# Graph message-passing layer, selective-scan block and mixture-of-experts feed-forward network

A Trainium2 kernel in raw Bass, and a series of changes to it. Each change is traced through the code, then its result is given.

The batch of 16 is split in two halves of 64 partitions each, so that G = 8 groups hold two images apiece, and a prologue computes the graph layer into res. Every engine then runs its own program: TensorE, ScalarE, VectorE and GpSimd loop over the groups, and one TensorE body projects group i + 2, sums the scan of group i and runs the expert matmuls of group i - 1. All matmul results lie in one PSUM tensor P of eight banks, six of which the code names BB, XD, XA, XB, XC and YS, and which it reuses for several purposes. Counting semaphores order the engines: a producer raises one with then_inc, and a consumer awaits a count that grows with the group g through wait_ge or since.

## The inputs

The reference program's inputs, by name, type and shape:

~~~text
x: float32 [16, 64, 16, 16]
L0_conv_W1: float32 [64, 64]
L0_conv_b1: float32 [64]
L0_conv_Wl: float32 [9, 256, 128]
L0_conv_bl: float32 [9, 128]
L0_conv_Wr: float32 [9, 256, 128]
L0_conv_Wf: float32 [128, 256]
L0_conv_bf: float32 [256]
L0_conv_W2: float32 [64, 64]
L0_conv_b2: float32 [64]
L1_attn_W_in: float32 [64, 256]
L1_attn_b_in: float32 [256]
L1_attn_W_conv: float32 [128, 128]
L1_attn_b_conv: float32 [128]
L1_attn_A_log: float32 [128, 16]
L1_attn_W_bc: float32 [128, 32]
L1_attn_b_bc: float32 [32]
L1_attn_W_dt: float32 [128, 128]
L1_attn_b_dt: float32 [128]
L1_attn_W_out: float32 [128, 64]
L1_attn_b_out: float32 [64]
L1_ffn_Wr: float32 [64, 8]
L1_ffn_br: float32 [8]
L1_ffn_ln_g: float32 [8, 64]
L1_ffn_ln_b: float32 [8, 64]
L1_ffn_W1: float32 [8, 64, 256]
L1_ffn_b1: float32 [8, 256]
L1_ffn_W2: float32 [8, 256, 64]
L1_ffn_b2: float32 [8, 64]
~~~

## The kernel

This version passes the check below. Parts that the changes do not touch are left out, as marked.

~~~python
import concourse.bass as bass
from concourse import mybir
from contextlib import ExitStack
B, D, HW = 16, 64, 256
HALF = B // 2
G = HALF
T = 2 * HW
HID, NODES, NE = 128, 64, 9
NODE = {"A": (0, 32), "B": (32, 48), "C": (48, 64)}
EDGES = [("A", "B"), ("B", "A"), ("A", "C"), ("C", "A"), ("B", "C"), ("C", "B"), ("A", "A"), ("B", "B"), ("C", "C")]
INNER, ST = 128, 16
BLK = INNER // ST
NBLK = INNER // BLK
SLOTS = NBLK // 2
CHUNKS = 4
BY_PE = (8, 9, 10, 11, 12, 13, 14, 15)
EXP, FH = 8, 256
KC = FH // 128
NROWS = EXP * KC + NE + 2 + 1 + 1 + 1 + EXP + 1 + EXP + EXP
EPS = 1e-5
R, _at = {}, 0
for _name, _n in (("b1", EXP * KC), ("bl", NE), ("b_in", 2), ("b_conv", 1), ("b_dt", 1),
# ... lines 23 to 26 left out
SEMS = """ld_x0 ld_x1 ld_rows ld_wgn ld_wr ld_wl ld_wf ld_wssm ld_ffn ld_dup
# ... lines 28 to 38 left out
def rep(ap, axis, n):
    v = ap.unsqueeze(axis)
    return v.broadcast_to([*v.shape[:axis], n, *v.shape[axis + 1:]])
def build(nc, x, cW1, cb1, Wl, bl, Wr, Wf, bf, cW2, cb2, W_in, b_in, W_conv, b_conv, A_log, W_bc, b_bc,
          W_dt, b_dt, W_out, b_out, fWr, fbr, ln_g, ln_b, W1, b1, W2, b2, out):
    fp32, f32r = mybir.dt.float32, mybir.dt.float32r
    ALU = mybir.AluOpType
    ACT = mybir.ActivationFunctionType
    AX = mybir.AxisListType.X
    dt_dram = nc.dram_tensor("dt_scratch", (2, BLK, NBLK, T), fp32, kind="Internal").ap()
    u_dram = nc.dram_tensor("u_scratch", (2, BLK, NBLK, T), fp32, kind="Internal").ap()
    ctx = ExitStack()
    with ctx:
        def sb(name, shape, dt=fp32):
            return ctx.enter_context(nc.sbuf_tensor(name, shape, dt))
        S = {n: ctx.enter_context(nc.semaphore(n)) for n in SEMS}
        def since(eng, name, count):
            if count <= 0:
                return
            eng.wait_ge(S[name], count)
        def so_far(g, ahead):
            return min(g + ahead, G)
# ... lines 61 to 79 left out
        rank = sb("rank", [128, 4, EXP])
        selD = sb("selD", [128, len(BY_PE), 128], f32r)
        D2 = sb("D2", [128, T], f32r)
        epst = sb("epst", [128, 1])
        eps2t = sb("eps2t", [128, 1])
        onet = sb("onet", [128, 1])
        cols = sb("cols", [128, NROWS])
        bbc = sb("bbc", [2, ST])
        bbx = sb("bbx", [2, ST, BLK])
        bbcol = sb("bbcol", [128, 2])
        Wins = sb("Wins", [128, 2 * INNER])
        WmT2 = sb("WmT2", [128, 2, 64])
        Wzs = sb("Wzs", [128, 2, 128])
        Wgs = sb("Wgs", [128, 2, 128])
        bz = sb("bz", [128, 1])
        Als = sb("Als", [128, ST])
        Aneg = sb("Aneg", [128, NBLK])
        Aexp = sb("Aexp", [128, NBLK])
        Wbcs = sb("Wbcs", [128, 2 * ST])
        Wrep = sb("Wrep", [128, 2, ST, BLK])
        Wdts = sb("Wdts", [128, INNER])
        Wouts = sb("Wouts", [128, D])
        Wrt = sb("Wrt", [128, 2, EXP])
        brs = sb("brs", [128, EXP])
        W1H = sb("W1H", [128, EXP, FH], f32r)
        W1L = sb("W1L", [128, EXP, FH], f32r)
# ... lines 106 to 119 left out
        RING = 8
# ... lines 121 to 137 left out
        def within(buf, at, shape):
            n = 1
            for d in shape:
                n *= d
            names = "abcd"[:len(shape)]
            view = buf[:, at:at + n]
            if len(shape) > 1:
                view = view.rearrange("p (" + " ".join(names) + ") -> p " + " ".join(names), **dict(zip(names[1:], shape[1:])))
            return view, at + n
# ... lines 147 to 163 left out
        cb1s, at = within(buf1, at, [NODES])
        cW1bd, at = within(buf1, at, [2 * NODES])
        rows, at = within(buf1[0:NROWS], at, [128])
        assert at <= NBLK * T
        P = ctx.enter_context(nc.psum_tensor("P", [128, 8, 512], fp32))
        BB = 2
        XD, XA, XB, XC, YS = 3, 4, 5, 6, 7
        v = nc.vector
        a_ = nc.scalar
        pe = nc.tensor
        gp = nc.gpsimd
        chances = P[:, XC, 64:64 + 4 * EXP].rearrange("p (c e) -> p c e", e=EXP)
        def gbank(g):
            return XC if g < 2 else XB
        def node_edges(t):
            return [i for i, (_, d) in enumerate(EDGES) if d == t]
        xv = x.rearrange("(h b) d l w -> h d b (l w)", h=2)
        ov = out.rearrange("(h b) d l w -> h d b (l w)", h=2)
        block = ctx.enter_context(nc.Block())
        def step_out(eng, g, p):
            eng.wait_ge(S["dt"], g + 1)
            eng.dma_start(dt_dram[p].rearrange("e j t -> j e t"), dts[:, p, :]).then_inc(S["dt_out"], 16)
            eng.wait_ge(S["u"], g + 1)
            eng.dma_start(u_dram[p].rearrange("e j t -> j e t"), u[:, :]).then_inc(S["u_out"], 16)
        def loads(c, g):
            return 16 * (g if c == 0 else g + 1)
# ... lines 190 to 207 left out
        def sp_out(sp_, g, p):
            sp_.wait_ge(S["acc"], EXP * (g + 1))
            for h in range(2):
                sp_.dma_start(ov[h, :, g:g + 1, :], acc[64 * h:64 * h + 64, p:p + 1, :]).then_inc(S["out_sem"], 16)
        @block.sync
        def _(sp_):
# ... lines 214 to 227 left out
            def row(name, ap, off=0):
                sp_.dma_start(rows[R[name] + off:R[name] + off + ap.shape[0], 0:ap.shape[-1]], ap).then_inc(S["ld_rows"], 16)
            row("b1", b1.rearrange("e (k f) -> (e k) f", f=128))
            row("bl", bl)
            sp_.dma_start(rows[R["b_in"]:R["b_in"] + 1, :], b_in[0:INNER].unsqueeze(0)).then_inc(S["ld_rows"], 16)
            sp_.dma_start(rows[R["b_in"] + 1:R["b_in"] + 2, :].rearrange("p (q c e) -> p q c e", q=4, c=4),
                          b_in[INNER:2 * INNER].rearrange("(c q e) -> q c e", c=4, q=4).unsqueeze(0)).then_inc(S["ld_rows"], 16)
            row("b_conv", b_conv.unsqueeze(0))
            row("b_dt", b_dt.unsqueeze(0))
# ... lines 237 to 258 left out
        def step_input(eng, by, g, p):
            eng.wait_ge(S["sp_ln"], g + 1)
            eng.wait_ge(S["sp_relu"], g + 1)
            since(eng, "dt_out", 16 * (g - 1))
            since(eng, "dlo", g - 1)
            by.tensor_tensor(dts[:, p, :], rl[:, :], sp[:, :], ALU.add).then_inc(S["dt"], 1)
            eng.wait_ge(S["dt"], g + 1)
            by.tensor_tensor(u[:, :], dts[:, p, :], xc[:, p, :], ALU.mult).then_inc(S["u"], 1)
        def pool_restart(eng, g, c):
            if 4 * c not in BY_PE:
                since(eng, f"dt_in{c}", loads(c, g))
            gp.memset(av[:, 4 * c:4 * c + 4, :].rearrange("p m (h f) -> p m h f", h=2)[:, :, :, 0:1], 0.0).then_inc(S["col0"], 1)
        def pool_slot(eng, g, p, n):
            eng.wait_ge(S["scan"], SLOTS * g + n + 1)
            if n == 0:
                eng.wait_ge(S["cs"], g + 1)
            at = (SLOTS * g + n) % RING
            gp.tensor_tensor(hs[:, at, :, :], hs[:, at, :, :],
                             rep(Cs[:, p, :], 1, 2), ALU.mult).then_inc(S["cm"], 1)
        def pool_acc(eng, g, p, e):
            eng.wait_ge(S["me"], EXP * g + e + 1)
            if e == 0:
                since(eng, "out_sem", 32 * g)
                prev = t1[:, p, :]
            else:
                eng.wait_ge(S["acc"], EXP * g + e)
                prev = acc[:, p, :]
            gp.tensor_tensor(acc[:, p, :], prev, mes[:, e % 4, :], ALU.add).then_inc(S["acc"], 1)
        def pool_dlo(eng, g):
            eng.wait_ge(S["dhi"], g + 1)
            gp.tensor_tensor(D2[0:64, :], dts[64:128, g % 2, :], D2[64:128, :], ALU.subtract).then_inc(S["dlo"], 1)
        def pool_x2(eng, g):
            eng.wait_ge(S["xn2"], 2 * (g + 1))
            eng.wait_ge(S["xh2"], 2 * (g + 1))
            eng.wait_ge(S["cm"], min(SLOTS * (g + 1) + 2, SLOTS * G))
            since(eng, "acc", EXP * g)
            gp.tensor_tensor(X2[64:128, :], xnt2[:, :], X2[0:64, :], ALU.subtract).then_inc(S["xl2"], 1)
# ... lines 296 to 309 left out
            gp.tensor_tensor(vv[:, :, :, 1, :], w4, vv[:, :, :, 0, :], ALU.subtract).then_inc(S["vlo"], 1)
        @block.gpsimd
        def _(eng):
            gp.memset(cW1bd[:, :], 0.0).then_inc(S["k_cw1"], 1)
            gp.memset(ident[:, :], 0.0).then_inc(S["k_zero"], 1)
            gp.memset(avg_m[:, :], 0.0).then_inc(S["k_zero"], 1)
            gp.memset(cW2bd[:, :], 0.0).then_inc(S["k_zero"], 1)
            gp.memset(Wrt[:, :, :], 0.0).then_inc(S["k_zero"], 1)
            gp.memset(pair_m[:, :], 0.5).then_inc(S["k_zero"], 1)
            gp.memset(gsel[:, :], 1.0).then_inc(S["k_zero"], 1)
            gp.memset(selWf[:, :, :, :], 0.0).then_inc(S["k_zero"], 1)
            gp.memset(selS[:, :, :], 0.0).then_inc(S["k_zero"], 1)
            gp.memset(Wzs[:, :, :], 0.0).then_inc(S["k_zero"], 1)
            gp.memset(Wgs[:, :, :], 0.0).then_inc(S["k_zero"], 1)
            eng.wait_ge(S["k_zero"], 10)
            for h in range(2):
                gp.memset(avg_m[64 * h:64 * h + 64, 64 * h:64 * h + 64], 1.0 / D).then_inc(S["k_misc"], 1)
            eng.wait_ge(S["k_misc"], 2)
            gp.affine_select(out=ident[:, :], in_=ident[:, :], compare_op=ALU.not_equal, fill=1.0, base=0,
                             pattern=[[-1, 128]], channel_multiplier=1).then_inc(S["k_ident"], 1)
            pv = pair_m[:, :].rearrange("p (a b) -> p a b", b=2)
            gp.affine_select(out=pv, in_=pv, compare_op=ALU.is_ge, fill=0.0, base=0,
                             pattern=[[-2, 64], [0, 2]], channel_multiplier=1).then_inc(S["k_sel"], 1)
            gp.affine_select(out=gsel[:, :], in_=gsel[:, :], compare_op=ALU.is_ge, fill=0.0, base=0,
                             pattern=[[-BLK, NBLK]], channel_multiplier=1).then_inc(S["k_sel"], 1)
            gp.affine_select(out=selWf[:, :, :, :], in_=selWf[:, :, :, :], compare_op=ALU.not_equal, fill=1.0, base=0,
                             pattern=[[-1, EXP], [-2 * EXP, 2], [0, 64]], channel_multiplier=1).then_inc(S["k_sel"], 1)
# ... lines 337 to 339 left out
            gp.affine_select(out=gsel[:, :], in_=gsel[:, :], compare_op=ALU.is_ge, fill=0.0, base=BLK - 1,
                             pattern=[[BLK, NBLK]], channel_multiplier=-1).then_inc(S["k_sel"], 1)
            gp.affine_select(out=selWf[:, :, :, :], in_=selWf[:, :, :, :], compare_op=ALU.not_equal, fill=1.0, base=-EXP,
                             pattern=[[-1, EXP], [-2 * EXP, 2], [0, 64]], channel_multiplier=1).then_inc(S["k_sel"], 1)
# ... lines 344 to 374 left out
            pool_dlo(eng, 0)
            def body(i, p, nxt, nxt2, prev):
                q = 1 - p
                def weighted(lo):
                    if prev is not None:
                        for e in range(lo, lo + 2):
                            pool_acc(eng, prev, q, e)
# ... lines 382 to 418 left out
            for e in range(EXP):
                pool_acc(eng, G - 1, 1, e)
        def act_lnA1(eng, g, bank=XD):
            eng.wait_ge(S["cen1"], g + 1)
            since(eng, "var1", g)
            a_.activation(sq[:, :], P[:, bank, 0:HW], ACT.Square).then_inc(S["sq1"], 1)
        def act_lnA2(eng, g, bank=XD):
            eng.wait_ge(S["var1"], g + 1)
            since(eng, "xn1", g)
            a_.activation(rs[:, :], P[:, bank, HW:T], ACT.Ln, bias=epst[:, 0:1]).then_inc(S["ln1"], 1)
            eng.wait_ge(S["ln1"], g + 1)
            a_.activation(rs[:, :], rs[:, :], ACT.Exp, scale=-0.5).then_inc(S["rs1"], 1)
        def act_siluz(eng, g):
            eng.wait_ge(S["z_mm"], g + 1)
            since(eng, "c_rep_mm", g - 1)
            since(eng, "b_mm", g - 1)
            since(eng, "u", g - 1)
            a_.activation(xc[:, g % 2, :], P[:, XA, :], ACT.Silu, bias=bz[:, 0:1]).then_inc(S["xc"], 1)
        def act_silug(eng, g):
            eng.wait_ge(S["g_mm"], g + 1)
            since(eng, "yg", g - 2)
            a_.activation(sg[:, g % 3, :], P[:, gbank(g), :], ACT.Silu, bias=cols[:, R["b_in"] + 1:R["b_in"] + 2]).then_inc(S["sg"], 1)
        def act_abs(eng, g):
            eng.wait_ge(S["dtz_mm"], g + 1)
            since(eng, "dt", g)
            a_.activation(sp[:, :], P[:, XA, :], ACT.Abs, bias=cols[:, R["b_dt"]:R["b_dt"] + 1]).then_inc(S["sp_abs"], 1)
        def act_softplus(eng, g):
            eng.wait_ge(S["sp_abs"], g + 1)
            a_.activation(sp[:, :], sp[:, :], ACT.Exp, scale=-1.0).then_inc(S["sp_exp"], 1)
            eng.wait_ge(S["sp_exp"], g + 1)
            a_.activation(sp[:, :], sp[:, :], ACT.Ln, bias=onet[:, 0:1]).then_inc(S["sp_ln"], 1)
        def act_c(eng, g, p, bank=XC):
            eng.wait_ge(S["c_rep_mm"], g + 1)
            since(eng, "cm", SLOTS * (g - 1))
            a_.activation(Cs[:, p, :], P[:, bank, :], ACT.Identity, bias=bbcol[:, 1:2]).then_inc(S["cs"], 1)
        def act_dhi(eng, g):
            eng.wait_ge(S["dt"], g + 1)
            since(eng, "dt_pe", len(BY_PE) * g)
            a_.activation(D2[64:128, :], dts[64:128, g % 2, :], ACT.Copy).then_inc(S["dhi"], 1)
        def act_decay(eng, g, *blocks):
            for m in blocks:
                steps = av[:, m, :].rearrange("p (h f) -> p h f", h=2)[:, :, 1:HW]
                if m in BY_PE:
                    eng.wait_ge(S["dt_pe"], len(BY_PE) * g + BY_PE.index(m) + 1)
                    since(eng, "scan", SLOTS * (g - 1) + m // 2 + 1)
                    dt_of = P[:, (YS, XA)[m % 2], :].rearrange("p (h f) -> p h f", h=2)[:, :, 1:HW]
                elif g == 0 and m < 4:
                    eng.wait_ge(S["pdt"], m + 1)
                    dt_of = P[:, (YS, XB)[m % 2], :].rearrange("p (h f) -> p h f", h=2)[:, :, 1:HW]
                else:
                    if m % 4 == 0:
                        eng.wait_ge(S[f"dt_in{m // 4}"], loads(m // 4, g))
                    dt_of = steps
                a_.activation(steps, dt_of, ACT.Exp, scale=Aneg[:, m:m + 1]).then_inc(S["aexp"], 1)
        def act_lnF1(eng, g):
            eng.wait_ge(S["cen2"], g + 1)
            since(eng, "var2", g)
            a_.activation(sq2[:, :], P[:, XB, 0:HW], ACT.Square).then_inc(S["sq2"], 1)
        def act_rs2(eng, g):
            a_.activation(rs2[:, :], P[:, XB, HW:T], ACT.Ln, bias=epst[:, 0:1]).then_inc(S["ln2"], 1)
        def act_rq(eng, g):
            a_.activation(rqs[:, :], P[:, XB, HW:T], ACT.Ln, scale=1.0 + EPS, bias=eps2t[:, 0:1]).then_inc(S["lnq"], 1)
        def act_rs2_exp(eng, g):
            eng.wait_ge(S["ln2"], g + 1)
            a_.activation(rs2[:, :], rs2[:, :], ACT.Exp, scale=-0.5).then_inc(S["rs2"], 1)
        def act_rq_exp(eng, g):
            eng.wait_ge(S["lnq"], g + 1)
            a_.activation(rqs[:, :], rqs[:, :], ACT.Exp, scale=-0.5).then_inc(S["rq"], 1)
# ... lines 487 to 501 left out
        def act_router(eng, g):
            eng.wait_ge(S["dd"], g + 1)
            a_.activation(chances, rt[:, 1], ACT.Exp).then_inc(S["ex"], 1)
        def act_wt(eng, g):
            eng.wait_ge(S["wtr"], 2 * (g + 1))
            since(eng, "wb_mm", EXP * g)
            a_.activation(wT[:, :], P[0:32, XD, 0:HW], ACT.Copy).then_inc(S["wtc"], 1)
        def act_wb(eng, g, r):
            eng.wait_ge(S["wb_mm"], EXP * g + 2 * r + 2)
            if r == 0:
                since(eng, "me", EXP * g)
            a_.activation(wbs[:, 2 * r:2 * r + 2, :].rearrange("p e f -> p (e f)"), P[:, YS, :], ACT.Copy).then_inc(S["wb"], 1)
        def act_gelu(eng, g, p):
            for r in (2 * p, 2 * p + 1):
                eng.wait_ge(S["f1"], EXP * KC * g + r + 1)
                since(eng, "f2", EXP * KC * g + max(r - 3, 0))
                a_.activation(hb[:, r % 4, :], P[:, (XA, XB)[r % 2], :], ACT.Gelu, bias=b1c[:, r:r + 1]).then_inc(S["gl"], 1)
        @block.scalar
        def _(eng):
# ... lines 521 to 589 left out
            a_.preload_act_table_set("natural_log_exp_and_others")
            act_abs(eng, 0)
            act_softplus(eng, 0)
            eng.wait_ge(S["b_mm"], 1)
            a_.activation(B0, P[:, BB, :], ACT.Identity, bias=bbcol[:, 0:1]).then_inc(S["b0"], 1)
            act_lnA1(eng, 1)
            act_decay(eng, 0, 0, 1)
            act_c(eng, 0, 0, XA)
            act_lnA2(eng, 1)
            act_decay(eng, 0, 2, 3)
            act_dhi(eng, 0)
            a_.preload_act_table_set("silu_and_others")
            act_siluz(eng, 1)
            act_silug(eng, 0)
            act_silug(eng, 1)
            a_.preload_act_table_set("natural_log_exp_and_others")
            act_decay(eng, 0, 4, 5)
            act_abs(eng, 1)
            act_softplus(eng, 1)
            for i in range(G):
                body(i, i % 2, i + 1 if i + 1 < G else None, i + 2 if i + 2 < G else None, i - 1 if i > 0 else None)
            act_lnF1(eng, G - 1)
            act_lnF2(eng, G - 1)
            act_router(eng, G - 1)
            a_.preload_act_table_set("gelu_and_others")
            for n in range(EXP):
# ... lines 616 to 621 left out
        MIXED = (XA, XB, 0, 1)
        def dve_slot(eng, g, n):
# ... lines 624 to 636 left out
            eng.wait_ge(S["bm"], SLOTS * g + n + 1)
            eng.wait_ge(S["aexp"], NBLK * g + 2 * n + 2)
            if n % 2 == 0:
                eng.wait_ge(S["col0"], 2 if 2 * n in BY_PE else 2 * g + c + 3)
            since(eng, "ysum", 4 * g + n // 2 + 1 - RING // 2)
            v.tensor_tensor_scan(hs[:, (SLOTS * g + n) % RING].rearrange("p a t -> p (a t)"), av[:, 2 * n:2 * n + 2, :].rearrange("p a t -> p (a t)"),
                                 ring.rearrange("p a t -> p (a t)"), 0.0, ALU.mult, ALU.add).then_inc(S["scan"], 1)
        def dve_xn(eng, g, bank=XD):
            eng.wait_ge(S["rs1"], g + 1)
            since(eng, "g_mm", g)
            v.tensor_tensor(xnt[:, :], P[:, bank, 0:HW], rs[:, :], ALU.mult).then_inc(S["xn1"], 1)
        def dve_relu(eng, g):
            bdt = cols[:, R["b_dt"]:R["b_dt"] + 1]
            eng.wait_ge(S["sp_abs"], g + 1)
            since(eng, "u_out", 16 * g)
            if g == 1:
                eng.wait_ge(S["pu"], 4)
            v.tensor_scalar(rl[:, :], P[:, XA, :], bdt, 0.0, ALU.add, ALU.max).then_inc(S["sp_relu"], 1)
        def dve_gate(eng, g):
            eng.wait_ge(S["ysum"], 4 * (g + 1))
            eng.wait_ge(S["sg"], g + 1)
            since(eng, "po", g)
            v.tensor_tensor(ygs[:, :], P[:, YS, :], sg[:, g % 3, :], ALU.mult).then_inc(S["yg"], 1)
        def dve_t1(eng, g, p):
            eng.wait_ge(S["po"], g + 1)
            v.scalar_tensor_tensor(out=t1[:, p, :], in0=P[:, XC, 0:HW], scalar=cols[:, R["b_out"]:R["b_out"] + 1],
                                   in1=res[:, slice(g * HW, g * HW + HW)], op0=ALU.add, op1=ALU.add).then_inc(S["t1"], 1)
        def dve_lnF(eng, g):
            eng.wait_ge(S["rs2"], g + 1)
            since(eng, "lg", 2 * g)
            v.tensor_tensor(tns[:, :], P[:, XB, 0:HW], rs2[:, :], ALU.mult).then_inc(S["tn"], 1)
# ... lines 668 to 681 left out
        def dve_router1(eng, g):
            logits = P[:, XC, 0:4 * EXP].rearrange("p (c e) -> p c e", e=EXP)
            eng.wait_ge(S["lg"], 2 * (g + 1))
            v.tensor_reduce(rv[:, 0], logits, AX, ALU.max).then_inc(S["m1"], 1)
            eng.wait_ge(S["m1"], g + 1)
            since(eng, "ex", g)
            v.tensor_tensor(rt[:, 1], logits, rep(rv[:, 0], 2, EXP), ALU.subtract).then_inc(S["dd"], 1)
# ... lines 689 to 715 left out
        def dve_expert(eng, g, e):
            if e % 2 == 0:
                eng.wait_ge(S["f2"], EXP * KC * g + 2 * KC * (e // 2 + 1))
                eng.wait_ge(S["wb"], EXP // 2 * g + e // 2 + 1)
            since(eng, "acc", EXP * g + max(e - 3, 0))
            v.scalar_tensor_tensor(out=mes[:, e % 4, :], in0=P[:, (XC, XD)[e // 2 % 2], HW * (e % 2):HW * (e % 2) + HW],
                                   scalar=cols[:, R["b2"] + e:R["b2"] + e + 1], in1=wbs[:, e, :],
                                   op0=ALU.add, op1=ALU.mult).then_inc(S["me"], 1)
        @block.vector
        def _(eng):
# ... lines 726 to 750 left out
            def features(fh):
                for c in range(2):
                    eng.wait_ge(S["ht_mm"], 2 * fh + c + 1)
                    v.tensor_tensor(hT[:, fh].rearrange("p (h b) n -> p b h n", h=2)[:, 4 * c:4 * c + 4],
                                    P[:, 2 * fh + c, :].rearrange("p (b h n) -> p b h n", h=2, n=NODES),
                                    rep(rep(cb1s[:, :], 1, 2), 1, 4), ALU.add).then_inc(S["ht_ev"], 1)
# ... lines 757 to 771 left out
            v.tensor_copy(bbcol[:, :], P[:, 7, 208:210]).then_inc(S["bbcol"], 1)
            v.tensor_copy(cols[:, :], P[:, 7, 0:NROWS]).then_inc(S["cols_ev"], 1)
            for h in range(2):
                v.tensor_copy(WmT2[:, h, :], P[:, 7, 128:192]).then_inc(S["wmt_ev"], 1)
            eng.wait_ge(S["cols_ev"], 1)
            for ti, t in enumerate("ABC"):
                e0, e1, e2 = (R["bl"] + i for i in node_edges(t))
                v.tensor_tensor(blsum[:, ti:ti + 1], cols[:, e0:e0 + 1], cols[:, e1:e1 + 1], ALU.add).then_inc(S["bls_ready"], 1)
            eng.wait_ge(S["bls_ready"], 3)
            for ti, t in enumerate("ABC"):
                e2 = R["bl"] + node_edges(t)[2]
                v.tensor_tensor(blsum[:, ti:ti + 1], blsum[:, ti:ti + 1], cols[:, e2:e2 + 1], ALU.add).then_inc(S["bls_ready"], 1)
            eng.wait_ge(S["bls_ready"], 6)
            eng.wait_ge(S["prep2"], 2)
            eng.wait_ge(S["k_zero"], 10)
            for h in range(2):
                q = slice(64 * h, 64 * h + 64)
                v.tensor_copy(Wzs[q, h, :], P[q, 7, 0:128]).then_inc(S["wz"], 1)
                v.tensor_copy(Wgs[q, h, :].rearrange("p (q c e) -> p q c e", q=4, c=4),
                              Wins[q, INNER:2 * INNER].rearrange("p (c q e) -> p q c e", c=4, q=4)).then_inc(S["wz"], 1)
            v.tensor_tensor(bz[:, :], P[:, 7, 128:129], cols[:, R["b_conv"]:R["b_conv"] + 1], ALU.add).then_inc(S["bz"], 1)
            eng.wait_ge(S["a_exp"], 1)
            v.tensor_scalar(Aneg[:, :], Aexp[:, :], -1.0, None, ALU.mult).then_inc(S["a_neg"], 1)
            for i in range(2):
                v.tensor_copy(Wrep[:, i], rep(Wbcs[:, ST * i:ST * i + ST], 2, BLK)).then_inc(S["wbr"], 1)
            for ti, t in enumerate("ABC"):
                eng.wait_ge(S["c_mm"], 3)
                v.tensor_scalar(cT[:, ti, :], P[:, 6, B * ti:B * ti + B], blsum[:, ti:ti + 1], None, ALU.add).then_inc(S["c_ev"], 1)
            eng.wait_ge(S["c_ev"], 3)
            eng.wait_ge(S["o_mm"], 3)
            for ti, t in enumerate("ABC"):
                lo, hi = NODE[t]
                n = hi - lo
                bank, at = ((4, 0), (5, 0), (5, B * n))[ti]
                v.tensor_tensor(rT[:, :, lo:hi], P[:, bank, at:at + B * n].rearrange("p (b n) -> p b n", n=n),
                                rep(cT[:, ti, :], 2, n), ALU.add).then_inc(S["r_add"], 1)
            eng.wait_ge(S["k_zero"], 8)
            for k in range(4):
                v.tensor_copy(selS[:, k, BLK * k:BLK * k + BLK], mask8[:, :]).then_inc(S["k_selu"], 1)
# ... lines 811 to 814 left out
            def outputs(c):
                eng.wait_ge(S["out_mm"], c + 1)
                v.tensor_tensor(gn[:, 2 * c:2 * c + 2, :], P[:, c, :].rearrange("p (b f) -> p b f", f=HW),
                                rep(bfs[:, :], 1, 2), ALU.add).then_inc(S["out_ev"], 1)
            def residual(c):
                eng.wait_ge(S["y_mm"], c + 1)
                v.scalar_tensor_tensor(out=res[:, 512 * c:512 * c + 512], in0=P[:, MIXED[c], :], scalar=cols[:, R["cb2"]:R["cb2"] + 1],
                                       in1=res[:, 512 * c:512 * c + 512], op0=ALU.add, op1=ALU.add).then_inc(S["res_ready"], 1)
# ... lines 823 to 832 left out
            residual(3)
            def body(i, p, nxt, nxt2, prev):
                q = 1 - p
                def experts(lo):
                    if prev is not None:
                        dve_expert(eng, prev, lo)
                        dve_expert(eng, prev, lo + 1)
# ... lines 840 to 856 left out
                if i == 0:
                    eng.wait_ge(S["prep2"], 3)
                    v.tensor_tensor(b1c[:, :], P[:, XB, 0:EXP * KC], cols[:, R["b1"]:R["b1"] + EXP * KC], ALU.add).then_inc(S["b1c"], 1)
                dve_slot(eng, i, 3)
                dve_slot(eng, i, 4)
# ... lines 862 to 869 left out
                if nxt is None:
                    last = hs[:, (SLOTS * G - 1) % RING, :, :]
                    eng.wait_ge(S["cm"], SLOTS * G - 1)
                    eng.wait_ge(S["scan"], SLOTS * G)
                    v.tensor_tensor(last, last, rep(Cs[:, p, :], 1, 2), ALU.mult).then_inc(S["cm"], 1)
                experts(6)
            for i in range(G):
# ... lines 877 to 886 left out
        def pe_sum(eng, g, k):
            eng.wait_ge(S["cm"], SLOTS * g + 2 * k + 2)
            if k == 0:
                since(eng, "yg", g)
                eng.wait_ge(S["aexp"], NBLK * g + 15)
                since(eng, "wb", EXP // 2 * min(g, G - 1))
            for q in range(4):
                n = 2 * k + q // 2
                last = pe.matmul(P[32 * q:32 * q + 32, YS, :], selS[:, k, :], hs[:, (SLOTS * g + n) % RING, q % 2, :],
                                 start=(k == 0), stop=(k == 3))
            last.then_inc(S["ysum"], 1)
        def pe_cenA(eng, g, bank=XD):
            since(eng, "me", EXP * (g - 3))
            pe.matmul(P[:, bank, 0:HW], cen_m[:, :], res[:, slice(g * HW, g * HW + HW)], start=True, stop=True).then_inc(S["cen1"], 1)
        def pe_varA(eng, g, bank=XD):
            eng.wait_ge(S["sq1"], g + 1)
            pe.matmul(P[:, bank, HW:T], avg_m[:, :], sq[:, :], start=True, stop=True).then_inc(S["var1"], 1)
        def pe_projz(eng, g):
            eng.wait_ge(S["xn1"], g + 1)
            since(eng, "sp_relu", g)
            if g == 1:
                eng.wait_ge(S["cs"], 1)
            since(eng, "aexp", NBLK * (g - 1))
            since(eng, "gl", EXP * KC * (g - 2) - 1)
            for h in range(2):
                last = pe.matmul(P[:, XA, HW * h:HW * h + HW], Wzs[:, h, :], xnt[:, :], start=True, stop=True)
            last.then_inc(S["z_mm"], 1)
        def pe_projg(eng, g):
            if g < 2:
                since(eng, "cs", g)
                since(eng, "sg", g)
            since(eng, "gl", EXP * KC * (g - 2))
            for h in range(2):
                last = pe.matmul(P[:, gbank(g), HW * h:HW * h + HW], Wgs[:, h, :], xnt[:, :], start=True, stop=True)
            last.then_inc(S["g_mm"], 1)
        def pe_dtz(eng, g):
            eng.wait_ge(S["xc"], g + 1)
            pe.matmul(P[:, XA, :], Wdts[:, :], xc[:, g % 2, :], start=True, stop=True).then_inc(S["dtz_mm"], 1)
        def pe_b(eng, g):
            eng.wait_ge(S["xc"], g + 1)
            since(eng, "bm", SLOTS * g)
            pe.matmul(P[:, BB, :], Wrep[:, 0].rearrange("p s e -> p (s e)"), xc[:, g % 2, :], start=True, stop=True).then_inc(S["b_mm"], 1)
        def pe_c(eng, g, bank=XC):
            if bank == XC:
                eng.wait_ge(S["sg"], g + 1)
            else:
                eng.wait_ge(S["sp_relu"], g + 1)
            since(eng, "t1", g - 1)
            pe.matmul(P[:, bank, :], Wrep[:, 1].rearrange("p s e -> p (s e)"), xc[:, g % 2, :], start=True, stop=True).then_inc(S["c_rep_mm"], 1)
        def pe_po(eng, g):
            eng.wait_ge(S["yg"], g + 1)
            since(eng, "me", EXP * g)
            eng.wait_ge(S["sg"], so_far(g, 3))
            for h in range(2):
                last = pe.matmul(P[64 * h:64 * h + 64, XC, 0:HW], Wouts[:, :], ygs[:, HW * h:HW * h + HW], start=True, stop=True)
            last.then_inc(S["po"], 1)
        def pe_cenF(eng, g, p):
            eng.wait_ge(S["t1"], g + 1)
            since(eng, "gl", EXP * KC * g)
            pe.matmul(P[:, XB, 0:HW], cen_m[:, :], t1[:, p, :], start=True, stop=True).then_inc(S["cen2"], 1)
        def pe_varF(eng, g):
            eng.wait_ge(S["sq2"], g + 1)
            pe.matmul(P[:, XB, HW:T], avg_m[:, :], sq2[:, :], start=True, stop=True).then_inc(S["var2"], 1)
        def pe_spread(eng, g, m):
            eng.wait_ge(S["dlo"], g + 1)
            if m == 8:
                since(eng, "yg", g)
            elif m == 9:
                eng.wait_ge(S["sp_relu"], so_far(g, 2))
            else:
                eng.wait_ge(S["aexp"], NBLK * g + m - 1)
            pe.matmul(P[:, (YS, XA)[m % 2], :], selD[:, m - BY_PE[0], :], D2[:, :],
                      start=True, stop=True).then_inc(S["dt_pe"], 1)
        def pe_dt0(eng, m):
            if m >= 2:
                eng.wait_ge(S["aexp"], m - 1)
            pe.matmul(P[:, (YS, XB)[m % 2], :], sel0[:, m, :], dts[:, 0, :], start=True, stop=True).then_inc(S["pdt"], 1)
        def pe_u0(eng, m):
            pe.matmul(P[:, m % 2, :], sel0[:, m, :], u[:, :], start=True, stop=True).then_inc(S["pu"], 1)
        def pe_router(eng, g):
            eng.wait_ge(S["cs"], so_far(g, 3))
            pe.matmul(P[:, XC, 0:4 * EXP], ident[:, :], rep(brs[:, :], 1, 4), start=True, stop=False).then_inc(S["lgb"], 1)
            eng.wait_ge(S["tn"], g + 1)
            for q in range(2):
                pe.matmul(P[:, XC, 2 * EXP * q:2 * EXP * q + 2 * EXP], tns[:, 128 * q:128 * q + 128],
                          Wrt[:, :, :].rearrange("p h e -> p (h e)"), start=False, stop=(q == 1)).then_inc(S["lg"], 1)
        def pe_wt(eng, g):
            eng.wait_ge(S["vlo"], g + 1)
            eng.wait_ge(S["xn1"], so_far(g, 4))
            since(eng, "me", EXP * g)
            for q in range(2):
                pe.transpose(P[0:32, XD, 128 * q:128 * q + 128], vv[:, q].rearrange("p h r e -> p (h r e)"), ident[:, :]).then_inc(S["wtr"], 1)
        def pe_wb(eng, g, r):
            if r == 0:
                eng.wait_ge(S["wtc"], g + 1)
            else:
                eng.wait_ge(S["wb"], EXP // 2 * g + r)
            for e in (2 * r, 2 * r + 1):
                pe.matmul(P[:, YS, HW * (e % 2):HW * (e % 2) + HW], selW[:, e, :], wT[:, :],
                          start=True, stop=True).then_inc(S["wb_mm"], 1)
# ... lines 987 to 1011 left out
        def pe_pair(eng, g, p):
            if p < EXP:
                pe_f1(eng, g, 2 * p)
                pe_f1(eng, g, 2 * p + 1)
            if p > 0:
                pe_f2(eng, g, 2 * p - 2)
                pe_f2(eng, g, 2 * p - 1)
        def pe_warm(eng, n, bank=YS):
            for _ in range(n):
                pe.matmul(P[:, bank, :], W1H[:, 0, 0:128], W1H[:, 0:2, :].rearrange("p e f -> p (e f)"), start=True, stop=True)
        @block.tensor
        def _(eng):
# ... lines 1024 to 1026 left out
            eng.wait_ge(S["gn_dsq"], 2)
            pe.matmul(P[:, 0, 2 * HALF:3 * HALF], pair_m[:, :], gdev[:, 1, :], start=True, stop=True).then_inc(S["gn_var"], 1)
            eng.wait_ge(S["ld_wgn"], 48)
            eng.wait_ge(S["gn_ln"], 1)
            def features(fh):
                for b in range(HALF):
                    if fh == 0:
                        eng.wait_ge(S["gn_out"], b + 1)
                    last = pe.matmul(P[:, 2 * fh + b // 4, 128 * (b % 4):128 * (b % 4) + 128], gn[:, b, 128 * fh:128 * fh + 128],
                                     cW1bd[:, :], start=True, stop=True)
                    if b % 4 == 3:
                        last.then_inc(S["ht_mm"], 1)
            features(0)
            features(1)
# ... lines 1041 to 1043 left out
            eng.wait_ge(S["ld_wssm"], 160)
            pe.transpose(P[:, 7, 128:192], Wins[0:64, 0:128], ident[0:64, 0:64]).then_inc(S["prep1"], 1)
            eng.wait_ge(S["a_selx"], 1)
            pe.matmul(P[:, 7, 192:192 + NBLK], Asel[:, :, :].rearrange("p s e -> p (s e)"), gsel[:, :], start=True, stop=True).then_inc(S["prep1"], 1)
            eng.wait_ge(S["bbx"], 1)
            pe.transpose(P[:, 7, 208:210], bbx[:, :, :].rearrange("p s e -> p (s e)"), ident[0:2, 0:2]).then_inc(S["prep1"], 1)
            eng.wait_ge(S["wrs_ready"], 6)
            eng.wait_ge(S["ht_ev"], 4)
            for ti, t in enumerate("ABC"):
# ... lines 1053 to 1055 left out
                for fh in range(2):
                    last = pe.matmul(P[:, bank, at:at + B * n], Wrsum[:, ti, fh, :], hT[:, fh, :, lo:hi], start=(fh == 0), stop=(fh == 1))
                last.then_inc(S["o_mm"], 1)
            eng.wait_ge(S["wmt_ev"], 2)
            eng.wait_ge(S["a_exp"], 1)
            pe.matmul(P[:, 7, 0:128], WmT2[:, :, :].rearrange("p h d -> p (h d)"), Wcv[:, :], start=True, stop=True).then_inc(S["prep2"], 1)
            pe.matmul(P[:, 7, 128:129], Wcv[:, :], cols[:, R["b_in"]:R["b_in"] + 1], start=True, stop=True).then_inc(S["prep2"], 1)
            eng.wait_ge(S["ld_wl"], 32)
            eng.wait_ge(S["mu_ready"], 9)
            for ti, t in enumerate("ABC"):
                todo = [(i, fh) for i in node_edges(t) for fh in range(2)]
                for n, (i, fh) in enumerate(todo):
                    last = pe.matmul(P[:, 6, B * ti:B * ti + B], Wls[:, i, fh, :], mu[:, "ABC".index(EDGES[i][0]), fh, :],
                                     start=(n == 0), stop=(n == len(todo) - 1))
                last.then_inc(S["c_mm"], 1)
            eng.wait_ge(S["ld_wf"], 64)
            def outputs(c):
                eng.wait_ge(S["r_ready"], c // 2 + 1)
                for b in range(2 * c, 2 * c + 2):
                    for h in range(2):
                        last = pe.matmul(P[64 * h:64 * h + 64, c, HW * (b % 2):HW * (b % 2) + HW], rT[:, HALF * h + b, :], Wfs[:, :],
                                         start=True, stop=True)
                last.then_inc(S["out_mm"], 1)
            def mixed(c):
                eng.wait_ge(S["out_ev"], c + 1)
                pe.matmul(P[:, MIXED[c], :], cW2bd[:, :], gn[:, 2 * c:2 * c + 2, :].rearrange("p b f -> p (b f)"), start=True, stop=True).then_inc(S["y_mm"], 1)
            outputs(0)
            outputs(1)
            eng.wait_ge(S["c_ev"], 3)
            eng.wait_ge(S["r_add"], 3)
            eng.wait_ge(S["wz"], 4)
            eng.wait_ge(S["bz"], 1)
            mixed(0)
            outputs(2)
            eng.wait_ge(S["k_misc"], 14)
            eng.wait_ge(S["res_ready"], 1)
            pe_cenA(eng, 0, XA)
            pe_varA(eng, 0, XA)
            mixed(1)
            pe_projz(eng, 0)
            outputs(3)
            pe_dtz(eng, 0)
            pe_projg(eng, 0)
            mixed(2)
            mixed(3)
            eng.wait_ge(S["wbr"], 2)
            pe_b(eng, 0)
            eng.wait_ge(S["k_sel0"], 4)
            eng.wait_ge(S["dt"], 1)
            eng.wait_ge(S["res_ready"], 2)
            pe_dt0(eng, 0)
            pe_dt0(eng, 1)
            pe_cenA(eng, 1)
            eng.wait_ge(S["u"], 1)
            eng.wait_ge(S["res_ready"], 4)
            pe_u0(eng, 0)
            pe_u0(eng, 1)
            pe_c(eng, 0, XA)
            pe_varA(eng, 1)
            pe_dt0(eng, 2)
            pe_dt0(eng, 3)
            eng.wait_ge(S["scan"], 1)
            pe_u0(eng, 2)
            pe_u0(eng, 3)
            pe_projz(eng, 1)
            pe_projg(eng, 1)
            pe_dtz(eng, 1)
            eng.wait_ge(S["aexp"], 4)
            eng.wait_ge(S["ld_ffn"], 32)
            for e in range(EXP):
                for k in range(KC):
                    last = pe.matmul(P[:, XB, KC * e + k:KC * e + k + 1], W1r[0:64, e, 128 * k:128 * k + 128],
                                     cols[0:64, R["ln_b"] + e:R["ln_b"] + e + 1], start=True, stop=True)
            last.then_inc(S["prep2"], 1)
            eng.wait_ge(S["k_selu"], 4)
            eng.wait_ge(S["k_seld"], len(BY_PE))
            def body(i, p, nxt, nxt2, prev):
                q = 1 - p
# ... lines 1134 to 1140 left out
                if prev is not None:
                    eng.wait_ge(S["xn1"], so_far(prev, 3))
                    since(eng, "me", EXP * prev)
                    pe_warm(eng, 2, XD)
# ... lines 1145 to 1161 left out
                    pe_pair(eng, prev, 0)
                    pe_f1(eng, prev, 2)
                    pe_f1(eng, prev, 3)
                    pe_wt(eng, prev)
                    pe_f2(eng, prev, 0)
                    pe_f2(eng, prev, 1)
                    for n in range(2, 6):
                        pe_pair(eng, prev, n)
                        pe_wb(eng, prev, n - 2)
                    for n in range(6, 8):
                        pe_pair(eng, prev, n)
                if nxt2 is not None:
                    pe_projz(eng, nxt2)
                    pe_projg(eng, nxt2)
                if prev is not None:
                    pe_pair(eng, prev, 8)
                if nxt is not None:
                    pe_b(eng, nxt)
                if nxt2 is not None:
                    pe_dtz(eng, nxt2)
                for k in range(4):
                    if k == 3 and nxt is None:
                        pe_warm(eng, 10, XB)
                    pe_sum(eng, i, k)
            for i in range(G):
                if i == 1:
                    eng.wait_ge(S["k_selw"], 1)
                    eng.wait_ge(S["ld_dup"], 64)
                    eng.wait_ge(S["ffn_l"], 1)
                    eng.wait_ge(S["b1c"], 1)
                body(i, i % 2, i + 1 if i + 1 < G else None, i + 2 if i + 2 < G else None, i - 1 if i > 0 else None)
            pe_po(eng, G - 1)
# ... lines 1194 to 1211 left out
_INS = [('x', 'x'), ('L0_conv_W1', 'cW1'), ('L0_conv_b1', 'cb1'), ('L0_conv_Wl', 'Wl'), ('L0_conv_bl', 'bl'),
# ... lines 1213 to 1218 left out
def kernel(**inputs):
# ... lines 1220 to 1225 left out
    for name, short in _INS:
        a = _np.ascontiguousarray(inputs[name])
        arrays[f"in_{name}"] = a
        args[short] = nc.dram_tensor(f"in_{name}", a.shape, _mybir.dt.from_np(a.dtype), kind="ExternalInput").ap()
    args["out"] = nc.dram_tensor("out_0", (B, D, 16, 16), _mybir.dt.float32, kind="ExternalOutput").ap()
# ... lines 1231 to 1234 left out
~~~

## The check

Each version is built for the chip and then run in the instruction-level simulator with its race detector on. The run must end, and the outputs must be finite and agree with the reference within bounds. A version can fail by a data race (a PSUM bank conflict among them), a semaphore race, a deadlock, NaN or inf, wrong values, a read of memory that it has not written, or a refusal by the build. The simulator fills memory that was never written with NaN and refuses most reads of bytes that still belong to an earlier tile.

## Change 1, to the kernel above

~~~diff
--- before.py
+++ after.py
@@ -1083,7 +1083,7 @@
             outputs(1)
             eng.wait_ge(S["c_ev"], 3)
             eng.wait_ge(S["r_add"], 3)
-            eng.wait_ge(S["wz"], 4)
+            eng.wait_ge(S["wz"], 2)
             eng.wait_ge(S["bz"], 1)
             mixed(0)
             outputs(2)
~~~

The change lowers the TensorE wait on wz, placed before mixed(0), from four to two of the four copies that fill Wzs and Wgs. Two things are to be checked: whether all four copies are complete before pe_projz and pe_projg read Wzs and Wgs, and whether the copies that read bank 7 of P are complete before pe_dt0 writes bank YS.

VectorE issues four copies, `Wzs[q, h, :]` and `Wgs[q, h, :]` for h = 0 and 1, and then the `tensor_tensor` that writes `bz[:, :]` and raises bz. TensorE still awaits `S["bz"], 1` on the next line, ahead of mixed(0), pe_projz(eng, 0) and pe_projg(eng, 0). The copies for h = 1 read and write partitions 64 to 127, so their start quadrant is 2. The bz instruction reads `P[:, 7, 128:129]` and writes bz from partition 0, quadrant 0. By the Trainium skill's page "VectorE: DVE Perf Modes", such a change of start quadrant holds an instruction until every earlier Vector instruction has finished. The bz instruction comes behind the four copies in VectorE's queue, which is strict FIFO, and raises bz at its completion, so a bz count of 1 covers all four copies, with or without that hold and whatever count of wz is awaited.

For m = 0, `(YS, XB)[m % 2]` makes pe_dt0 write YS, bank 7. Of the four copies, the two into Wzs read bank 7, and both precede bz. The bz instruction reads bank 7 too, and its increment marks its own completion. TensorE passes that wait long before pe_dt0(eng, 0), so the bank is free of these readers.

Verdict: it passes the check.

Result: the version passed the check.

## Change 2, on top of change 1

~~~diff
--- before.py
+++ after.py
@@ -89,8 +89,8 @@
         bbcol = sb("bbcol", [128, 2])
         Wins = sb("Wins", [128, 2 * INNER])
         WmT2 = sb("WmT2", [128, 2, 64])
-        Wzs = sb("Wzs", [128, 2, 128])
-        Wgs = sb("Wgs", [128, 2, 128])
+        Wzs = sb("Wzs", [128, 128])
+        Wgs = sb("Wgs", [128, 128])
         bz = sb("bz", [128, 1])
         Als = sb("Als", [128, ST])
         Aneg = sb("Aneg", [128, NBLK])
@@ -319,9 +319,7 @@
             gp.memset(gsel[:, :], 1.0).then_inc(S["k_zero"], 1)
             gp.memset(selWf[:, :, :, :], 0.0).then_inc(S["k_zero"], 1)
             gp.memset(selS[:, :, :], 0.0).then_inc(S["k_zero"], 1)
-            gp.memset(Wzs[:, :, :], 0.0).then_inc(S["k_zero"], 1)
-            gp.memset(Wgs[:, :, :], 0.0).then_inc(S["k_zero"], 1)
-            eng.wait_ge(S["k_zero"], 10)
+            eng.wait_ge(S["k_zero"], 8)
             for h in range(2):
                 gp.memset(avg_m[64 * h:64 * h + 64, 64 * h:64 * h + 64], 1.0 / D).then_inc(S["k_misc"], 1)
             eng.wait_ge(S["k_misc"], 2)
@@ -599,8 +597,8 @@
             act_decay(eng, 0, 2, 3)
             act_dhi(eng, 0)
             a_.preload_act_table_set("silu_and_others")
+            act_silug(eng, 0)
             act_siluz(eng, 1)
-            act_silug(eng, 0)
             act_silug(eng, 1)
             a_.preload_act_table_set("natural_log_exp_and_others")
             act_decay(eng, 0, 4, 5)
@@ -783,12 +781,9 @@
                 v.tensor_tensor(blsum[:, ti:ti + 1], blsum[:, ti:ti + 1], cols[:, e2:e2 + 1], ALU.add).then_inc(S["bls_ready"], 1)
             eng.wait_ge(S["bls_ready"], 6)
             eng.wait_ge(S["prep2"], 2)
-            eng.wait_ge(S["k_zero"], 10)
-            for h in range(2):
-                q = slice(64 * h, 64 * h + 64)
-                v.tensor_copy(Wzs[q, h, :], P[q, 7, 0:128]).then_inc(S["wz"], 1)
-                v.tensor_copy(Wgs[q, h, :].rearrange("p (q c e) -> p q c e", q=4, c=4),
-                              Wins[q, INNER:2 * INNER].rearrange("p (c q e) -> p q c e", c=4, q=4)).then_inc(S["wz"], 1)
+            v.tensor_copy(Wzs[:, :], P[:, 7, 0:128]).then_inc(S["wz"], 1)
+            v.tensor_copy(Wgs[:, :].rearrange("p (q c e) -> p q c e", q=4, c=4),
+                          Wins[:, INNER:2 * INNER].rearrange("p (c q e) -> p q c e", c=4, q=4)).then_inc(S["wz"], 1)
             v.tensor_tensor(bz[:, :], P[:, 7, 128:129], cols[:, R["b_conv"]:R["b_conv"] + 1], ALU.add).then_inc(S["bz"], 1)
             eng.wait_ge(S["a_exp"], 1)
             v.tensor_scalar(Aneg[:, :], Aexp[:, :], -1.0, None, ALU.mult).then_inc(S["a_neg"], 1)
@@ -901,24 +896,20 @@
         def pe_varA(eng, g, bank=XD):
             eng.wait_ge(S["sq1"], g + 1)
             pe.matmul(P[:, bank, HW:T], avg_m[:, :], sq[:, :], start=True, stop=True).then_inc(S["var1"], 1)
-        def pe_projz(eng, g):
+        def pe_proj(eng, g):
             eng.wait_ge(S["xn1"], g + 1)
             since(eng, "sp_relu", g)
             if g == 1:
                 eng.wait_ge(S["cs"], 1)
+                eng.wait_ge(S["sg"], 1)
             since(eng, "aexp", NBLK * (g - 1))
-            since(eng, "gl", EXP * KC * (g - 2) - 1)
-            for h in range(2):
-                last = pe.matmul(P[:, XA, HW * h:HW * h + HW], Wzs[:, h, :], xnt[:, :], start=True, stop=True)
-            last.then_inc(S["z_mm"], 1)
-        def pe_projg(eng, g):
-            if g < 2:
-                since(eng, "cs", g)
-                since(eng, "sg", g)
-            since(eng, "gl", EXP * KC * (g - 2))
-            for h in range(2):
-                last = pe.matmul(P[:, gbank(g), HW * h:HW * h + HW], Wgs[:, h, :], xnt[:, :], start=True, stop=True)
-            last.then_inc(S["g_mm"], 1)
+            since(eng, "gl", EXP * KC * (g - 1))
+            def half(W, bank, h):
+                return pe.matmul(P[:, bank, HW * h:HW * h + HW], W[64 * h:64 * h + 64, :], xnt[64 * h:64 * h + 64, :], start=True, stop=True)
+            half(Wzs, XA, 0)
+            half(Wgs, gbank(g), 1)
+            half(Wzs, XA, 1).then_inc(S["z_mm"], 1)
+            half(Wgs, gbank(g), 0).then_inc(S["g_mm"], 1)
         def pe_dtz(eng, g):
             eng.wait_ge(S["xc"], g + 1)
             pe.matmul(P[:, XA, :], Wdts[:, :], xc[:, g % 2, :], start=True, stop=True).then_inc(S["dtz_mm"], 1)
@@ -1092,10 +1083,9 @@
             pe_cenA(eng, 0, XA)
             pe_varA(eng, 0, XA)
             mixed(1)
-            pe_projz(eng, 0)
+            pe_proj(eng, 0)
             outputs(3)
             pe_dtz(eng, 0)
-            pe_projg(eng, 0)
             mixed(2)
             mixed(3)
             eng.wait_ge(S["wbr"], 2)
@@ -1117,8 +1107,7 @@
             eng.wait_ge(S["scan"], 1)
             pe_u0(eng, 2)
             pe_u0(eng, 3)
-            pe_projz(eng, 1)
-            pe_projg(eng, 1)
+            pe_proj(eng, 1)
             pe_dtz(eng, 1)
             eng.wait_ge(S["aexp"], 4)
             eng.wait_ge(S["ld_ffn"], 32)
@@ -1171,8 +1160,7 @@
                     for n in range(6, 8):
                         pe_pair(eng, prev, n)
                 if nxt2 is not None:
-                    pe_projz(eng, nxt2)
-                    pe_projg(eng, nxt2)
+                    pe_proj(eng, nxt2)
                 if prev is not None:
                     pe_pair(eng, prev, 8)
                 if nxt is not None:
~~~

The change packs Wzs and Wgs without zero padding, merges pe_projz and pe_projg into pe_proj with 64-row matmuls, and reorders and recounts the related waits. Two things are to be checked: whether matmuls of different row halves never write one bank of P at the same time, and whether gl can reach EXP * KC * (g - 1) before anything queued behind pe_proj is needed.

`half` takes weights and xnt from rows 64h to 64h + 63 and writes all 128 partitions of a bank. For g = 0, TensorE issues `half(Wzs, XA, 0)` from row 0, `half(Wgs, gbank(g), 1)` from row 64, then `half(Wzs, XA, 1)` from row 64. The first and third both write XA, bank 4, in columns 0 to 255 and 256 to 511, and no wait stands between them. The Trainium skill's page "PSUM — Partial Sum Buffer" says that different row tiles cannot access one bank at the same time and that software must order them. Disjoint columns do not help, and row tiles overlap in the array although matmuls start and complete in order. The two Wgs halves meet in XC in the same way.

The gl count is a second fault. For g = 2 it is 16, awaited in body(0), while the pe_f1 calls for group 0 stand in body(1) as prev. It is met later: pe_proj(eng, 0) runs in the prologue, where the count is negative and `since` returns. The collision in XA comes first.

Verdict: it fails with a data race.

Result: the version failed with a data race.

~~~text
PsumBankConflict: PSUM bank conflict (core 0): PE WRITE(P) and the earlier PE WRITE(P) both use PSUM bank 4, partitions 0-31, and nothing orders them: the earlier instruction is PE instruction #65 and engine PE is only synchronized with PE instructions through #63. PSUM collision: two Tensor Engine matmuls from different row tiles (stationary operands at SBUF partitions 0 and 64, tiling mode 64x128) write the same PSUM bank quadrant (partitions 0-127 and 0-127) without ordering. The PE array runs different row tiles of one tiling mode concurrently; on trn2 this is NRT error 1004 (PSUM_COLLISION) at 4 or more fp32 columns per matmul and silently wrong sums at 1-2 columns. Order the two with a semaphore wait, or put them on different banks. (neuron-cc's scheduler fences such pairs, in a pass concourse does not run; Tile serializes the accesses to each PSUM bank.)
[cut]
~~~

## Change 3, to the kernel above

This one passes the check and is taken as given; later changes start from it.

~~~diff
--- before.py
+++ after.py
@@ -173,8 +173,6 @@
         pe = nc.tensor
         gp = nc.gpsimd
         chances = P[:, XC, 64:64 + 4 * EXP].rearrange("p (c e) -> p c e", e=EXP)
-        def gbank(g):
-            return XC if g < 2 else XB
         def node_edges(t):
             return [i for i, (_, d) in enumerate(EDGES) if d == t]
         xv = x.rearrange("(h b) d l w -> h d b (l w)", h=2)
@@ -433,11 +431,18 @@
             since(eng, "c_rep_mm", g - 1)
             since(eng, "b_mm", g - 1)
             since(eng, "u", g - 1)
-            a_.activation(xc[:, g % 2, :], P[:, XA, :], ACT.Silu, bias=bz[:, 0:1]).then_inc(S["xc"], 1)
+            if g < 2:
+                a_.activation(xc[:, g % 2, :], P[:, XA, :], ACT.Silu, bias=bz[:, 0:1]).then_inc(S["xc"], 1)
+            else:
+                eng.wait_ge(S["g_mm"], g + 1)
+                a_.activation(xc[:, g % 2, :].rearrange("p (h f) -> p h f", h=2), P[:, XA:XB + 1, 0:HW], ACT.Silu, bias=bz[:, 0:1]).then_inc(S["xc"], 1)
         def act_silug(eng, g):
             eng.wait_ge(S["g_mm"], g + 1)
             since(eng, "yg", g - 2)
-            a_.activation(sg[:, g % 3, :], P[:, gbank(g), :], ACT.Silu, bias=cols[:, R["b_in"] + 1:R["b_in"] + 2]).then_inc(S["sg"], 1)
+            if g < 2:
+                a_.activation(sg[:, g % 3, :], P[:, XC, :], ACT.Silu, bias=cols[:, R["b_in"] + 1:R["b_in"] + 2]).then_inc(S["sg"], 1)
+            else:
+                a_.activation(sg[:, g % 3, :].rearrange("p (h f) -> p h f", h=2), P[:, XA:XB + 1, HW:T], ACT.Silu, bias=cols[:, R["b_in"] + 1:R["b_in"] + 2]).then_inc(S["sg"], 1)
         def act_abs(eng, g):
             eng.wait_ge(S["dtz_mm"], g + 1)
             since(eng, "dt", g)
@@ -911,16 +916,28 @@
             for h in range(2):
                 last = pe.matmul(P[:, XA, HW * h:HW * h + HW], Wzs[:, h, :], xnt[:, :], start=True, stop=True)
             last.then_inc(S["z_mm"], 1)
+        def pe_proj(eng, g):
+            eng.wait_ge(S["xn1"], g + 1)
+            eng.wait_ge(S["sp_relu"], g)
+            eng.wait_ge(S["aexp"], NBLK * (g - 1))
+            since(eng, "gl", EXP * KC * (g - 2))
+            eng.wait_ge(S["b1c"], 1)
+            for h in range(2):
+                last = pe.matmul(P[:, (XA, XB)[h], 0:HW], Wzs[64 * h:64 * h + 64, h, :], xnt[64 * h:64 * h + 64, :], start=True, stop=True)
+            last.then_inc(S["z_mm"], 1)
+            for h in range(2):
+                last = pe.matmul(P[:, (XA, XB)[h], HW:T], Wgs[64 * h:64 * h + 64, h, :], xnt[64 * h:64 * h + 64, :], start=True, stop=True)
+            last.then_inc(S["g_mm"], 1)
         def pe_projg(eng, g):
-            if g < 2:
-                since(eng, "cs", g)
-                since(eng, "sg", g)
-            since(eng, "gl", EXP * KC * (g - 2))
-            for h in range(2):
-                last = pe.matmul(P[:, gbank(g), HW * h:HW * h + HW], Wgs[:, h, :], xnt[:, :], start=True, stop=True)
+            since(eng, "cs", g)
+            since(eng, "sg", g)
+            for h in range(2):
+                last = pe.matmul(P[:, XC, HW * h:HW * h + HW], Wgs[:, h, :], xnt[:, :], start=True, stop=True)
             last.then_inc(S["g_mm"], 1)
         def pe_dtz(eng, g):
             eng.wait_ge(S["xc"], g + 1)
+            if g >= 2:
+                eng.wait_ge(S["sg"], g + 1)
             pe.matmul(P[:, XA, :], Wdts[:, :], xc[:, g % 2, :], start=True, stop=True).then_inc(S["dtz_mm"], 1)
         def pe_b(eng, g):
             eng.wait_ge(S["xc"], g + 1)
@@ -1171,8 +1188,7 @@
                     for n in range(6, 8):
                         pe_pair(eng, prev, n)
                 if nxt2 is not None:
-                    pe_projz(eng, nxt2)
-                    pe_projg(eng, nxt2)
+                    pe_proj(eng, nxt2)
                 if prev is not None:
                     pe_pair(eng, prev, 8)
                 if nxt is not None:
~~~

## Change 4, on top of change 3

~~~diff
--- before.py
+++ after.py
@@ -920,7 +920,7 @@
             eng.wait_ge(S["xn1"], g + 1)
             eng.wait_ge(S["sp_relu"], g)
             eng.wait_ge(S["aexp"], NBLK * (g - 1))
-            since(eng, "gl", EXP * KC * (g - 2))
+            since(eng, "gl", EXP * KC * (g - 1))
             eng.wait_ge(S["b1c"], 1)
             for h in range(2):
                 last = pe.matmul(P[:, (XA, XB)[h], 0:HW], Wzs[64 * h:64 * h + 64, h, :], xnt[64 * h:64 * h + 64, :], start=True, stop=True)
~~~

The change raises the gl count that pe_proj awaits from EXP * KC * (g - 2) to EXP * KC * (g - 1). Two things are to be checked: whether the pe_f1 matmuls behind that count are issued on TensorE ahead of pe_proj for every g, and whether the act_gelu calls that raise gl stand ahead of act_siluz for the same g on ScalarE.

`EXP * KC` is 16, and TensorE calls `pe_proj(eng, nxt2)` in body(i) with g = i + 2. The pe_f1 calls printed there, direct or through pe_pair, take prev, which is g - 3. The count 16(g - 1) covers groups 0 to g - 2, yet group g - 2 has its pe_f1 matmuls in body(g - 1), behind this pe_proj. The first case is g = 2 in body(0): prev is None, gl is 0, and 16 is awaited.

On ScalarE, act_gelu for group 0 awaits f1, raised in body(1). In the version it starts from, pe_dtz for group 2 in body(0) awaits xc at 3, which act_siluz for group 2 raises. Gelus of group 0 ahead of that act_siluz would already close a circle there, so act_siluz stands first.

Now TensorE stops in pe_proj for gl at 16. ScalarE stops in act_siluz for z_mm at 3, with 2 from groups 0 and 1. The third z_mm increment is behind TensorE's wait, and every gl increment is behind act_siluz. Neither engine can move.

Verdict: it deadlocks.

Result: the version deadlocked.

~~~text
DeadlockException: Deadlock detected!
simulate(): machine quiescent with 5 timeline(s) still parked — deadlock:
  Core 0: PE waits for ACT, ACT waits for PE.
  Core 0: PE is stuck at I-3403 (EventSemaphore, just before kernel.py:926): gl (Sem239) is 0 and must be >= 16. ACT I-1090 (Activation, kernel.py:523) would add 1, but comes 47 instructions after I-1019, where ACT is stuck; 127 more instructions would add to it.
  Core 0: ACT is stuck at I-1019 (EventSemaphore, just before kernel.py:438): z_mm (Sem168) is 2 and must be >= 3. PE I-3405 (Matmult, kernel.py:926) would add 1, but comes 2 instructions after I-3403, where PE is stuck; 5 more instructions would add to it.
[cut]
~~~
